# A change to a kernel

A Trainium2 kernel in Tile for eight cores. Each change is traced through the code before it is run; then its result is given, and at the end why.

## The inputs

From the reference program:

~~~python
kernel_name = 'mk_xattn_seq_d1_seqx_r2_51e4e8'
~~~

The reference program's inputs, by name, type and shape, before any split over the cores:

~~~text
x: bfloat16 [4, 2048, 640]
ctx_768: bfloat16 [4, 154, 384]
L0_xattn_Wq: bfloat16 [640, 640]
L0_xattn_Wk: bfloat16 [384, 640]
L0_xattn_Wv: bfloat16 [384, 640]
L0_xattn_Wq_ca: bfloat16 [4, 640]
L0_xattn_Wk_ca: bfloat16 [384, 640]
L0_xattn_Wv_ca: bfloat16 [384, 640]
L0_xattn_Wout: bfloat16 [640, 640]
L0_xattn_b_out: bfloat16 [640]
~~~

## The kernel

This version passes the check below.

~~~python
import ml_dtypes
import numpy as np
from concourse import mybir, bass
from concourse.libnrt import PhysicalAddress, get_dma_mask_from_physical, logical_to_physical_core_id
BATCH = ("core_a", "core_b")
F32 = mybir.dt.float32
BF = mybir.dt.bfloat16
ALU = mybir.AluOpType
AX = mybir.AxisListType
ACTF = mybir.ActivationFunctionType
H, NH, D, SK, CAD, S = 640, 8, 80, 150, 384, 2048
SC = float(1.0 / np.sqrt(80.0))
CQ = 193
PAIRS = [(j, h) for j in range(5) for h in range(NH) if max(128 * j, D * h) < min(128 * j + 128, D * h + D)]
JH = [[h for (jj, h) in PAIRS if jj == j] for j in range(5)]
JOFF = [PAIRS.index((j, JH[j][0])) for j in range(5)]
def input_shard_spec():
    return {"x": (BATCH, None, None), "ctx_768": (BATCH, None, None)}
def _consts():
    p = np.arange(128)
    m = np.zeros((128, 5, 8), np.float32)
    for j in range(5):
        for h in range(8):
            v = 128 * j + p - D * h
            m[:, j, h] = (v >= 0) & (v < D)
    mask2 = np.stack([((p // 4) % 8) == h for h in range(8)], 1).astype(np.float32)
    sel = np.zeros((128, 128), np.float32)
    for t in range(4):
        sel[t] = (p % 4) == t
    cb = np.concatenate([np.eye(128, dtype=np.float32), sel, m.reshape(128, 40), mask2], 1).astype(ml_dtypes.bfloat16)
    idx = np.linspace(0, CAD - 1, S).astype(np.int64)
    e = np.zeros((2, 98, 1024), np.float32)
    for half in range(2):
        for t in range(1024):
            w = t // 512
            c = idx[1024 * half + t] - 191 * half - 95 * w
            e[half, c, t] = 1.0
    return cb, e.astype(ml_dtypes.bfloat16)
def kernel(tc, ins, outs):
    nc = tc.nc
    out = outs[0]
    x, ctx = ins["x"], ins["ctx_768"]
    W = {k: ins["L0_xattn_" + k][:] if k == "b_out" else ins["L0_xattn_" + k][:, :] for k in ("Wq", "Wk", "Wv", "Wq_ca", "Wk_ca", "Wv_ca", "Wout", "b_out")}
    cb, e = _consts()
    grp = np.repeat(np.eye(32, dtype=np.float32), 4, axis=0)
    id_d = nc.inline_tensor(np.concatenate([np.eye(128, dtype=np.float32), grp], 1), name="const_i")
    cb_d = nc.inline_tensor(cb, name="const_b")
    e_d = nc.inline_tensor(e, name="const_e")
    pid = nc.sync.partition_id()
    half = nc.sync.snap(pid % 2)
    big = tc.sbuf_pool(name="big", bufs=1)
    work = tc.sbuf_pool(name="work", bufs=2)
    psA = tc.psum_pool(name="psA", bufs=2)
    psB = tc.psum_pool(name="psB", bufs=3)
    psU = tc.psum_pool(name="psU", bufs=1)
    with big as bp, work as wp, psA as pa, psB as pb, psU as pu:
        T = lambda shape, dt, name: bp.tile(shape, dt, name=name)
        NT = 8
        y = [T([128, H], BF, f"y{i}") for i in range(NT)]
        EN = mybir.EngineType
        early = tc.sbuf_pool(name="early", bufs=1)
        ep = early.__enter__()
        T2 = lambda shape, dt, name: ep.tile(shape, dt, name=name)
        ctx1 = T2([128, CAD], BF, "ctx1")
        ctx2 = T2([26, CAD], BF, "ctx2")
        can = T2([4, CAD], BF, "can")
        wqca = T2([4, H], BF, "wqca")
        cbt = T([128, cb.shape[1]], BF, "cbt")
        et = T([98, 1024], BF, "et")
        xT = T2([128, 5, 1024], BF, "xT")
        wq = T2([128, 5, H], BF, "wq")
        wqT = T2([128, 5, H], BF, "wqT")
        wk = T2([128, 3, 320], BF, "wk")
        wv = T2([128, 3, 320], BF, "wv")
        wkca = T2([128, 3, H], BF, "wkca")
        wvca = T2([128, 3, 320], BF, "wvca")
        wo = T([128, 5, H], BF, "wo")
        xb = T([128, NT, H], BF, "xb")
        bb = T([128, H], BF, "bb")
        wz = T2([128, 512], BF, "wz")
        mine, far = half * 320, 320 - half * 320
        def wload(t, w):
            nc.sync.dma_start(out=t[:], in_=w.rearrange("(k p) f -> p k f", p=128))
        def wcols(t, w, c0, n0=0):
            nc.sync.dma_start(out=t[:, :, n0:n0 + 320], in_=w[:, bass.ds(c0, 320)].rearrange("(k p) f -> p k f", p=128))
        tok0 = [half * 1024, half * 1024 + 512]
        def xtload(g):
            nc.sync.dma_start_transpose(out=xT[:, :, 512 * g:512 * g + 512], in_=x[0, bass.ds(tok0[g], 512), :])
        manual = tc.manual_schedule(engines={EN.PE, EN.Activation, EN.DVE, EN.Pool, EN.SP})
        manual.__enter__()
        idf_t = T([128, 160], F32, "idf")
        idf = idf_t[:, 0:128]
        nc.scalar.dma_start(out=cbt[:], in_=cb_d[:, :])
        nc.scalar.dma_start(out=wqca[:], in_=W["Wq_ca"])
        nc.scalar.dma_start(out=can[:], in_=ctx[0, 150:154, :])
        xtload(0)
        nc.scalar.dma_start(out=ctx1[:], in_=ctx[0, 0:128, :])
        nc.scalar.dma_start(out=ctx2[:], in_=ctx[0, 128:154, :])
        wcols(wq, W["Wq"], mine)
        wcols(wq, W["Wq"], far, 320)
        halfv = nc.vector.snap(nc.vector.partition_id() % 2)
        xtload(1)
        nc.sync.dma_start_transpose(out=wqT[:], in_=W["Wq"])
        wload(wkca, W["Wk_ca"])
        wcols(wk, W["Wk"], mine)
        wcols(wvca, W["Wv_ca"], mine)
        wcols(wv, W["Wv"], mine)
        nc.sync.dma_start(out=et[:], in_=e_d[bass.ds(half, 1), :, :].squeeze(0))
        nc.sync.dma_start(out=idf_t[:], in_=id_d[:, :])
        mask1 = cbt[:, 256:296].rearrange("p (j h) -> p j h", h=8)
        mask2 = cbt[:, 296:304]
        idb = cbt[:, 0:128]
        sel = cbt[0:4, 128:256]
        bank = lambda dt=F32, nm="pb": pb.tile([128, 512 if dt == F32 else 1024], dt, name="pb")
        nc.vector.memset(wz[:], 0.0)
        dummy = wp.tile([128, 1], F32, name="dummy")
        nc.scalar.activation(dummy[:], wz[:, 0:1], ACTF.Exp)
        encT = T2([128, 3, 288], BF, "encT")
        caT = T2([128, 3, 160], BF, "caT")
        xbt = T2([128, 16, 8, 32], BF, "xbt")
        vz = T([128, 10, 160], BF, "vz")
        pp = [T([128, 8, 160], BF, f"pp{i}") for i in range(2)]
        nc.gpsimd.memset(encT[:, :, 144:160], 0.0)
        nc.gpsimd.memset(caT[:], 0.0)
        nc.gpsimd.memset(xbt[:, 0:8], 0.0)
        nc.gpsimd.memset(xbt[:, 0:8, :, 24:25], 1.0)
        nc.gpsimd.memset(vz[:, 0:5], 0.0)
        for t in pp:
            nc.gpsimd.memset(t[:, :, 150:160], 0.0)
        ps = bank()
        for i in range(5):
            nc.tensor.matmul(ps[:], wz[:, 0:128], wz[:], start=True, stop=True)
        ps = bank(BF)
        for j in range(5):
            nc.tensor.transpose(ps[:, 4 * j:4 * j + 4], wqca[:, 128 * j:128 * j + 128], idb[0:4, 0:4])
        wbd = T2([128, 5, 8, 4], BF, "wbd")
        nc.vector.tensor_tensor(
            wbd[:], ps[:, 0:20].rearrange("p (j t) -> p j t", t=4).unsqueeze(2).to_broadcast([128, 5, 8, 4]),
            mask1.unsqueeze(3).to_broadcast([128, 5, 8, 4]), ALU.mult)
        ps = bank()
        nc.tensor.matmul(ps[:, 0:CAD], sel, can[:], start=True, stop=True)
        psca = ps
        cabd = T2([128, 8, CQ], BF, "cabd")
        def cabuild(h0, h1):
            nc.vector.tensor_tensor(
                cabd[:, h0:h1], psca[:, bass.ds(halfv * 191, CQ)].unsqueeze(1).to_broadcast([128, h1 - h0, CQ]),
                mask2[:, h0:h1].unsqueeze(2).to_broadcast([128, h1 - h0, CQ]), ALU.mult)
        cabd2 = cabd[:].rearrange("p h c -> p (h c)")
        mu = T([128, 1], F32, "mu")
        fence = T([128, 2], BF, "fence")
        kp = T([128, 4, 128], BF, "kp")
        kraw = T2([128, 2, 128], F32, "kraw")
        kfar = T2([128, 2, 128], F32, "kfar")
        qT = T([128, 5, 1024], BF, "qT")
        pca = {}
        def enctr():
            ps = bank(BF)
            ps3 = ps[:, 0:480].rearrange("p (k c) -> p k c", c=160)
            for k in range(3):
                nc.tensor.transpose(ps3[:, k, 0:128], ctx1[:, 128 * k:128 * k + 128], idb)
                nc.tensor.transpose(ps3[:, k, 128:154], ctx2[:, 128 * k:128 * k + 128], idb[0:26, 0:26])
            nc.vector.tensor_copy(encT[:, :, 0:150], ps3[:, :, 0:150])
            nc.vector.tensor_copy(caT[:, :, 150:154], ps3[:, :, 150:154])
            nc.vector.tensor_copy(encT[:, :, 160:288], encT[:, :, 0:128])
        def kprime(g):
            ps = bank()
            for k in range(5):
                for q in range(4):
                    nc.tensor.matmul(ps[32 * q:32 * q + 32, 0:128], wbd[:, k].rearrange("p h t -> p (h t)"),
                                     xT[:, k, 512 * g + 128 * q:512 * g + 128 * q + 128],
                                     start=(k == 0), stop=(k == 4), skip_group_check=True)
            if g == 0:
                for k in range(5):
                    for q in range(4):
                        nc.tensor.matmul(ps[32 * q:32 * q + 32, 128:129], wbd[:, k].rearrange("p h t -> p (h t)"),
                                         xT[:, k, 0:1], start=False, stop=(k == 4), skip_group_check=True)
                nc.vector.tensor_scalar(kp[:, g, :], ps[:, 0:128], ps[:, 128:129], SC, op0=ALU.subtract, op1=ALU.mult)
                nc.vector.tensor_copy(mu[:], ps[:, 128:129])
            else:
                nc.vector.tensor_scalar(kp[:, g, :], ps[:, 0:128], mu[:], SC, op0=ALU.subtract, op1=ALU.mult)
            nc.vector.tensor_copy(kraw[:, g, :], ps[:, 0:128])
        def kprime_far():
            nc.vector.tensor_scalar(kp[:, 2:4, :], kfar[:], mu[:], SC, op0=ALU.subtract, op1=ALU.mult)
        def quad(g, hp):
            if hp == 0:
                pca[g] = ep.tile([128, 4, 8 * CQ], BF, name="pca", bufs=3)
            t = pca[g]
            ss = [pa.tile([128, 2, 512], F32, name="s") for _ in range(2)]
            for q in range(4):
                nc.tensor.matmul(ss[q // 2][:, q % 2, 0:2 * CQ], kp[32 * q:32 * q + 32, g, :],
                                 cabd2[32 * q:32 * q + 32, 2 * CQ * hp:2 * CQ * hp + 2 * CQ], start=True, stop=True)
            for a in range(2):
                nc.scalar.activation(t[:, 2 * a:2 * a + 2, 2 * CQ * hp:2 * CQ * hp + 2 * CQ], ss[a][:, :, 0:2 * CQ], ACTF.Exp)
        held = {}
        def qproj(g, m, eng=None, k0=0, k1=5):
            if k0 == 0:
                held[g, m] = bank()
            ps = held[g, m]
            for k in range(k0, k1):
                nc.tensor.matmul(ps[:], wq[:, k, 128 * m:128 * m + 128], xT[:, k, 512 * g:512 * g + 512],
                                 start=(k == 0), stop=(k == 4))
            if k1 < 5:
                return
            if eng is None:
                nc.vector.tensor_copy(qT[:, m, 512 * g:512 * g + 512], ps[:])
            else:
                nc.scalar.copy(qT[:, m, 512 * g:512 * g + 512], ps[:])
        u = pu.tile([128, 512], F32, name="u")
        def xbproj(g):
            for a in range(2):
                ps = bank()
                p4 = ps[:].rearrange("p (t h x) -> p t h x", t=2, h=8)
                for t in range(2):
                    kt = 4 * g + 2 * a + t
                    for j in range(5):
                        n = len(JH[j])
                        nc.tensor.matmul(p4[:, t, JH[j][0]:JH[j][0] + n, 0:24], xT[:, j, 128 * kt:128 * kt + 128],
                                         bbk[:, JOFF[j]:JOFF[j] + n, :],
                                         start=(t == 0 and j == 0), stop=(j == 4), skip_group_check=True)
                nc.vector.tensor_copy(xbt[:, 4 * g + 2 * a:4 * g + 2 * a + 2, :, 0:24], p4[:, :, :, 0:24])
        def capv(g):
            for q in range(4):
                kt = 4 * g + q
                for h in range(8):
                    r = 32 * (h % 4)
                    nc.tensor.matmul(u[r:r + 32, CQ * (h // 4):CQ * (h // 4) + CQ], xbt[:, kt, h, :],
                                     pca[g][:, q, CQ * h:CQ * h + CQ],
                                     start=(kt == 0 and h < 4), stop=(kt == 15), skip_group_check=True)
        qd = tc.dram_tile([H, 512], BF, name="qd")
        qh = T([80, 8, 1024], BF, "qh")
        kh = T([80, 8, SK], BF, "kh")
        kT = T2([128, 3, SK], BF, "kT")
        def qmap():
            nc.sync.dma_start(out=qd[:, :].rearrange("(j p) t -> p j t", p=128), in_=qT[:, :, 0:512])
            nc.sync.dma_start(out=qh[:, :, 0:512], in_=qd[:, :].rearrange("(h d) t -> d h t", d=80))
        def remap(dst, src, j, heads):
            for h in heads:
                lo, hi = max(128 * j, D * h), min(128 * j + 128, D * h + D)
                nc.sync.dma_start(out=dst(h)[lo - D * h:hi - D * h], in_=src(j)[lo - 128 * j:hi - 128 * j])
        def qmap1(j):
            remap(lambda h: qh[:, h, 512:1024], lambda j: qT[:, j, 512:1024], j, JH[j])
        def kproj():
            ps = bank()
            for j in range(3):
                m = 128 if j < 2 else 64
                for k in range(3):
                    nc.tensor.matmul(ps[0:m, SK * j:SK * j + SK], wk[:, k, 128 * j:128 * j + m], encT[:, k, 0:SK],
                                     start=(j == 0 and k == 0), stop=(k == 2), skip_group_check=True)
            nc.vector.tensor_scalar_mul(kT[:, 0:2, :].rearrange("p j c -> p (j c)"), ps[:, 0:2 * SK], SC)
            nc.vector.tensor_scalar_mul(kT[0:64, 2, :], ps[0:64, 2 * SK:3 * SK], SC)
            for j in range(3):
                remap(lambda h: kh[:, h, :], lambda j: kT[:, j, :], j, [h for h in JH[j] if h < 4])
        k2 = T([128, 5, 4], F32, "k2")
        k2d = T([128, 5, 3], F32, "k2d")
        k2b = T([128, 5, 8, 3], BF, "k2b")
        bbk = T([128, 12, 24], BF, "bbk")
        def k2proj():
            ps = bank()
            pk = ps[:, 0:20].rearrange("p (j t) -> p j t", t=4)
            for j in range(5):
                for k in range(3):
                    nc.tensor.matmul(pk[:, j, :], wkca[:, k, 128 * j:128 * j + 128], caT[:, k, 150:154],
                                     start=(j == 0 and k == 0), stop=(k == 2), skip_group_check=True)
            nc.vector.tensor_scalar_mul(k2[:], pk, SC)
            nc.vector.tensor_tensor(k2d[:], k2[:, :, 0:3], k2[:, :, 3:4].to_broadcast([128, 5, 3]), ALU.subtract)
            nc.vector.tensor_tensor(k2b[:], k2d[:].unsqueeze(2).to_broadcast([128, 5, 8, 3]),
                                    mask1.unsqueeze(3).to_broadcast([128, 5, 8, 3]), ALU.mult)
        def bproj():
            ps = bank()
            pbm = ps[:, 0:120].rearrange("p (j x) -> p j x", x=24)
            for jo in range(5):
                for j in range(5):
                    nc.tensor.matmul(pbm[:, jo, :], wqT[:, j, 128 * jo:128 * jo + 128], k2b[:, j].rearrange("p h t -> p (h t)"),
                                     start=(jo == 0 and j == 0), stop=(j == 4), skip_group_check=True)
            for j in range(5):
                n = len(JH[j])
                nc.vector.tensor_tensor(
                    bbk[:, JOFF[j]:JOFF[j] + n, :], pbm[:, j, :].unsqueeze(1).to_broadcast([128, n, 24]),
                    mask1[:, j, JH[j][0]:JH[j][0] + n].unsqueeze(2).to_broadcast([128, n, 24]), ALU.mult)
        VC = [sorted({(128 * c) // 160, (128 * c + 127) // 160}) for c in range(10)]
        def vproj(cs, eng):
            ps = bank()
            off, cps = 0, []
            for c in cs:
                n = 80 * len(VC[c])
                st = (128 * c) % 160
                h0 = VC[c][0]
                for k in range(3):
                    nc.tensor.matmul(ps[:, off:off + n], encT[:, k, st:st + 128], wv[:, k, 80 * h0:80 * h0 + n],
                                     start=(c == cs[0] and k == 0), stop=(k == 2), skip_group_check=True)
                split = 160 - st if st else 128
                for i, h in enumerate(VC[c]):
                    lo, hi = (0, min(split, 128)) if i == 0 else (split, 128)
                    r = lo
                    while r < hi:
                        step = min(hi - r, {0: 128, 32: 32, 64: 64, 96: 32}[r])
                        cps.append((r, step, c, 80 * i, off + 80 * i))
                        r += step
                off += n
            for r, step, c, o, po in cps:
                if eng == "act":
                    nc.scalar.copy(vz[r:r + step, c, o:o + 80], ps[r:r + step, po:po + 80])
                else:
                    nc.vector.tensor_copy(vz[r:r + step, c, o:o + 80], ps[r:r + step, po:po + 80])
        v2 = T([128, 4, 80], BF, "v2")
        def v2proj():
            ps = bank()
            for k in range(3):
                nc.tensor.matmul(ps[:, 0:320], caT[:, k, 26:154], wvca[:, k, :], start=(k == 0), stop=(k == 2))
            nc.vector.tensor_copy(v2[96:128].rearrange("p h d -> p (h d)"), ps[96:128, 0:320])
        def v2place():
            for h in range(4):
                c, r = divmod(160 * h + 150, 128)
                nc.sync.dma_start(out=vz[r:r + 4, c, 0:80], in_=v2[124:128, h, :])
        def warm(n):
            ps = bank()
            for i in range(n):
                nc.tensor.matmul(ps[:], wz[:, 0:128], wz[:], start=True, stop=True)
        p2e = T([128, NT, 8, 4], F32, "p2e")
        s4 = T([98, 2, 8, 4], F32, "s4")
        nc.vector.memset(s4[:], 0.0)
        def expand(w):
            ps = bank()
            for i in range(4):
                nc.tensor.matmul(ps[:, 32 * i:32 * i + 32], et[:, 512 * w + 128 * i:512 * w + 128 * i + 128], p2[:, w, :],
                                 start=(i == 0), stop=True, skip_group_check=True)
            p3 = ps[:, 0:128].rearrange("p (i x) -> p i x", x=32)
            for a in range(2):
                o = halfv * 16 if a == 0 else 16 - halfv * 16
                nc.vector.tensor_copy(p2e[:, 4 * w:4 * w + 4, 4 * a:4 * a + 4, :].rearrange("p i h t -> p i (h t)"), p3[:, :, bass.ds(o, 16)])
        st = {}
        def score(i, a, now=True):
            tk = slice(128 * i, 128 * i + 128)
            if a == 0:
                st[i] = dict(nm=wp.tile([128, 8], F32, name="nm"), l=wp.tile([128, 8], F32, name="l"), rl=wp.tile([128, 8], F32, name="rl"),
                             PT=wp.tile([128, 10, 128], BF, name="PT"), O=wp.tile([128, 8, 80], BF, name="O"), OT=wp.tile([128, 5, 128], BF, name="OT"))
            nm, l = st[i]["nm"], st[i]["l"]
            s = pa.tile([128, 2, 512], F32, name="s")
            for k in range(4):
                nc.tensor.matmul(s[:, k // 2, SK * (k % 2):SK * (k % 2) + SK], qh[:, 4 * a + k, tk], kh[:, 4 * a + k, :],
                                 start=(k % 2 == 0), stop=(k % 2 == 1), skip_group_check=True)
            st[i][a] = s
            if now:
                rowmax(i, a)
        def rowmax(i, a):
            nc.vector.tensor_reduce(st[i]["nm"][:, 4 * a:4 * a + 4], st[i][a][:, :, 0:300].rearrange("p b (h k) -> p b h k", k=SK),
                                    AX.X, ALU.max, negate=True)
        def expo(i, a):
            P, nm, l, s = pp[i % 2], st[i]["nm"], st[i]["l"], st[i][a]
            for k in range(4):
                h = 4 * a + k
                nc.scalar.activation(P[:, h, 0:SK], s[:, k // 2, SK * (k % 2):SK * (k % 2) + SK], ACTF.Exp,
                                     bias=nm[:, h:h + 1], accum_out=l[:, h:h + 1])
        def pca_(i, a):
            P, l = pp[i % 2], st[i]["l"]
            hs = slice(4 * a, 4 * a + 4)
            nc.gpsimd.tensor_tensor(P[:, hs, 150:154], p2e[:, i, hs, :], l[:, hs].unsqueeze(2).to_broadcast([128, 4, 4]), ALU.mult)
        def xbadd(i):
            nc.gpsimd.tensor_tensor(xb[:, i, :], xb[:, i, :], bb[:], ALU.add)
        def ptr(i, a):
            PT = st[i]["PT"]
            Pf = pp[i % 2][:].rearrange("p h k -> p (h k)")
            ps = bank(BF)
            for c in range(5):
                cc_ = 5 * a + c
                nc.tensor.transpose(ps[:, 128 * c:128 * c + 128], Pf[:, 128 * cc_:128 * cc_ + 128], idb)
            if a:
                nc.vector.reciprocal(st[i]["rl"][:], st[i]["l"][:])
                nc.vector.tensor_copy(PT[:, 5:10, :].rearrange("p c t -> p (c t)"), ps[:, 0:640])
            else:
                nc.scalar.copy(PT[:, 0:5, :].rearrange("p c t -> p (c t)"), ps[:, 0:640])
        def pv(i, a):
            PT, O, rl, l = st[i]["PT"], st[i]["O"], st[i]["rl"], st[i]["l"]
            ps = bank()
            for c in range(5 * a, 5 * a + 5):
                n = 80 * len(VC[c])
                o = 80 * (VC[c][0] - 4 * a)
                nc.tensor.matmul(ps[:, o:o + n], PT[:, c, :], vz[:, c, 0:n], start=(c == 5 * a), stop=(c == 5 * a + 4), skip_group_check=True)
            nc.vector.tensor_tensor(O[:, 4 * a:4 * a + 4, :], ps[:, 0:320].rearrange("p (h d) -> p h d", d=80),
                                    rl[:, 4 * a:4 * a + 4].unsqueeze(2).to_broadcast([128, 4, 80]), ALU.mult)
        def otr(i):
            O, OT = st[i]["O"], st[i]["OT"]
            Of = O[:].rearrange("p h d -> p (h d)")
            ps, p2_ = bank(BF), pu.tile([128, 1024], BF, name="u")
            for j in range(5):
                o = p2_[:, 128 * (j - 3):128 * (j - 3) + 128] if j >= 3 else ps[:, 128 * j:128 * j + 128]
                nc.tensor.transpose(o, Of[:, 128 * j:128 * j + 128], idb)
            nc.vector.tensor_copy(OT[:, 0:3, :].rearrange("p c t -> p (c t)"), ps[:, 0:384])
            nc.scalar.copy(OT[:, 3:5, :].rearrange("p c t -> p (c t)"), p2_[:, 0:256])
        def wout(i, a):
            OT = st[i]["OT"]
            ps = pu.tile([128, 512], F32, name="u") if a else bank()
            for j in range(5):
                nc.tensor.matmul(ps[:, 0:320], OT[:, j, :], wo[:, j, 320 * a:320 * a + 320], start=(j == 0), stop=(j == 4))
            nc.vector.tensor_tensor(y[i][:, 320 * a:320 * a + 320], ps[:, 0:320], xb[:, i, 320 * a:320 * a + 320], ALU.add)
        LIMIT = 60.0
        camax = T2([128, 1], F32, "camax")
        kmax = T2([128, 1], F32, "kmax")
        okf = T2([1, 2], F32, "okf")
        oki = T2([1, 1], mybir.dt.int32, "oki")
        def guard():
            nc.vector.tensor_reduce(kmax[:], kp[:].rearrange("p g k -> p (g k)"), AX.X, ALU.max, apply_absolute_value=True)
            nc.vector.tensor_tensor(kmax[:], kmax[:], camax[:], ALU.mult)
        def guard2():
            ps = bank()
            nc.tensor.matmul(ps[0:1, 0:32], kmax[:], idf_t[:, 128:160], start=True, stop=True)
            nc.vector.tensor_reduce(okf[:, 0:1], ps[0:1, 0:32], AX.X, ALU.max)
            nc.vector.tensor_scalar(oki[:], okf[:, 0:1], LIMIT, None, op0=ALU.is_le)
        mx4 = T2([98, 4], F32, "mx4")
        mx1 = T2([98, 1], F32, "mx1")
        nmB = T2([98, 2, 128], BF, "nmB")
        pex = T2([128, CQ], BF, "pex")
        cah = T2([128, CQ], BF, "cah")
        kpg = T2([128, 128], BF, "kpg")
        xbh = T2([128, 4, 32], BF, "xbh")
        def exact(tp):
            tph = tp[0:98, :].rearrange("p (w h x) -> p w h x", w=2, h=8)
            with tc.For_i(0, 8) as h:
                nc.vector.tensor_copy(cah[:], cabd[:, bass.ds(h, 1), :].squeeze(1))
                for w in range(2):
                    for q in range(4):
                        ps = bank()
                        nc.tensor.matmul(ps[0:98, :], cah[32 * q:32 * q + 32, 95 * w:95 * w + 98],
                                         kp[32 * q:32 * q + 32].rearrange("p g k -> p (g k)"), start=True, stop=True)
                        nc.vector.tensor_reduce(mx4[:, q:q + 1], ps[0:98, :], AX.X, ALU.max)
                    nc.vector.tensor_reduce(mx1[:], mx4[:], AX.X, ALU.max, negate=True)
                    nc.vector.tensor_copy(nmB[:, w, :], mx1[:].to_broadcast([98, 128]))
                acc = bank()
                nc.tensor.matmul(acc[0:98, 0:64], wz[:, 0:98], wz[:, 0:64], start=True, stop=False, skip_group_check=True)
                with tc.For_i(0, 4) as g:
                    nc.vector.tensor_copy(kpg[:], kp[:, bass.ds(g, 1), :].squeeze(1))
                    nc.vector.tensor_copy(xbh[:], xbt[:, bass.ds(g * 4, 4), bass.ds(h, 1), :].squeeze(2))
                    for q in range(4):
                        ps = bank()
                        nc.tensor.matmul(ps[:, 0:CQ], kpg[32 * q:32 * q + 32, :], cah[32 * q:32 * q + 32, :],
                                         start=True, stop=False, skip_group_check=True)
                        nc.tensor.matmul(ps[:, 0:98], nmB[:, 0, :], idb[0:98, 0:98], start=False, stop=False, skip_group_check=True)
                        nc.tensor.matmul(ps[:, 98:CQ], nmB[:, 1, :], idb[0:98, 3:98], start=False, stop=True, skip_group_check=True)
                        nc.scalar.activation(pex[:], ps[:, 0:CQ], ACTF.Exp)
                        for w in range(2):
                            nc.tensor.matmul(acc[0:98, 32 * w:32 * w + 32], pex[:, 95 * w:95 * w + 98], xbh[:, q, :],
                                             start=False, stop=False, skip_group_check=True)
                nc.vector.tensor_copy(tph[:, :, bass.ds(h, 1), :].squeeze(2), acc[0:98, 0:64].rearrange("p (w x) -> p w x", w=2))
        cabuild(0, 2)
        warm(2)
        kprime(0)
        warm(1)
        quad(0, 0)
        cabuild(2, 4)
        cabuild(4, 6)
        cabuild(6, 8)
        nc.vector.tensor_reduce(camax[:], psca[:, 0:CAD], AX.X, ALU.max, apply_absolute_value=True)
        enctr()
        qproj(0, 0, None, 0, 3)
        quad(0, 1)
        qproj(0, 0, None, 3, 5)
        qproj(0, 1, None, 0, 3)
        quad(0, 2)
        qproj(0, 1, None, 3, 5)
        qproj(0, 2, None, 0, 3)
        quad(0, 3)
        kprime(1)
        nc.gpsimd.tensor_copy(fence[:, 0:1], xT[:, 4, 1023:1024])
        nc.gpsimd.tensor_copy(fence[:, 1:2], wqT[:, 4, 639:640])
        with tc.collective(replica_groups=[list(range(8))], shared_outs=[kfar[:], xbt[:, 8:16], kh[:, 4:8, :], vz[:, 5:10, :]],
                           sems=4, stream="swap") as cx:
            def swap(dst, src, sem):
                for arm in tc.SwitchCoreId([EN.Pool], n=512):
                    rank = arm.logical % 8
                    tgt = logical_to_physical_core_id(arm.logical - rank + (rank ^ 1), arm.node_id_4, trn_type="TRN2")
                    pa_ = PhysicalAddress.from_phys(tgt)
                    cx.remote_dma(dst, src, remote_sem=sem, pid=pa_.pnc, routing_id=pa_.rid,
                                  dma_engine_mask=get_dma_mask_from_physical(arm.pa.phys, tgt))
            swap(kfar[:], kraw[:], cx.sems[0])
            cx.wait_inc(cx.sems[0], 16, acquire=[kfar[:]])
            qproj(0, 2, None, 3, 5)
            quad(1, 0)
            qproj(0, 3)
            quad(1, 1)
            qproj(0, 4)
            qmap()
            quad(1, 2)
            k2proj()
            kproj()
            quad(1, 3)
            kprime_far()
            bproj()
            vproj((3, 4), "dve")
            quad(2, 0)
            xbproj(0)
            v2proj()
            quad(2, 1)
            xbproj(1)
            swap(kh[:, 4:8, :], kh[:, 0:4, :], cx.sems[2])
            swap(xbt[:, 8:16], xbt[:, 0:8], cx.sems[1])
            vproj((0, 1, 2), "dve")
            v2place()
            quad(2, 2)
            guard()
            capv(0)
            quad(2, 3)
            swap(vz[:, 5:10, :], vz[:, 0:5, :], cx.sems[3])
            cx.wait_inc(cx.sems[1], 16, acquire=[xbt[:, 8:16]])
            cx.wait_inc(cx.sems[2], 16, acquire=[kh[:, 4:8, :]])
            cx.wait_inc(cx.sems[3], 16, acquire=[vz[:, 5:10, :]])
            qproj(1, 0)
            qmap1(0)
            nc.sync.dma_start(out=xb[:], in_=x[0, bass.ds(half * 1024, 1024), :].rearrange("(t p) f -> p t f", p=128))
            nc.sync.dma_start(out=bb[:], in_=W["b_out"].partition_broadcast(128))
            nc.sync.dma_start(out=wo[:, 0:2, :], in_=W["Wout"][bass.ds(mine, 256), :].rearrange("(k p) f -> p k f", p=128))
            nc.sync.dma_start(out=wo[0:64, 2, :], in_=W["Wout"][bass.ds(mine + 256, 64), :])
            nc.sync.dma_start(out=wo[64:128, 2, :], in_=W["Wout"][bass.ds(far, 64), :])
            nc.sync.dma_start(out=wo[:, 3:5, :], in_=W["Wout"][bass.ds(far + 64, 256), :].rearrange("(k p) f -> p k f", p=128))
            quad(3, 0)
            guard2()
            capv(1)
            quad(3, 1)
            qproj(1, 1)
            qmap1(1)
            ok = nc.values_load(oki[:], engines=[EN.PE, EN.Activation, EN.DVE, EN.Pool, EN.SP], skip_runtime_bounds_check_because="0/1 flag, only compared")
            quad(3, 2)
            qproj(1, 2)
            qmap1(2)
            xbadd(0)
            xbadd(1)
            quad(3, 3)
            capv(2)
        score(0, 0)
        capv(3)
        us = T2([128, 2, 2, 98], F32, "us")
        rl2 = T([98, 2, 8], F32, "rl2")
        prod = T2([98, 2, 8, 24], F32, "prod")
        m2 = T([98, 2, 8], F32, "m2")
        e4 = T([98, 2, 8, 4], F32, "e4")
        l2 = T([98, 2, 8], F32, "l2")
        p2 = T([98, 2, 32], BF, "p2")
        tp = pu.tile([128, 512], F32, name="u")
        tv = tp[0:98, :].rearrange("p (w h x) -> p w h x", w=2, h=8)
        def soft1(w):
            nc.vector.reciprocal(rl2[:, w], tv[:, w, :, 24])
            nc.vector.tensor_tensor(prod[:, w], tv[:, w, :, 0:24], rl2[:, w].unsqueeze(2).to_broadcast([98, 8, 24]), ALU.mult)
            nc.vector.tensor_reduce(s4[:, w, :, 0:3], prod[:, w].rearrange("p h (y t) -> p y t h", t=3), AX.X, ALU.add)
            nc.vector.tensor_reduce(m2[:, w], s4[:, w], AX.X, ALU.max)
            nc.vector.tensor_tensor(e4[:, w], s4[:, w], m2[:, w].unsqueeze(2).to_broadcast([98, 8, 4]), ALU.subtract)
        def soft2(w):
            nc.scalar.activation(e4[:, w], e4[:, w], ACTF.Exp)
        def soft3(w):
            nc.vector.tensor_reduce(l2[:, w], e4[:, w], AX.X, ALU.add)
            nc.vector.reciprocal(l2[:, w], l2[:, w])
            nc.vector.tensor_tensor(p2[:, w].rearrange("p (h t) -> p h t", t=4), e4[:, w], l2[:, w].unsqueeze(2).to_broadcast([98, 8, 4]), ALU.mult)
        uw = u[:, 0:2 * CQ].rearrange("p (a c) -> p a c", a=2)
        for w in range(2):
            nc.scalar.copy(us[:, w], uw[:, :, 95 * w:95 * w + 98])
        expo(0, 0)
        score(0, 1)
        for w in range(2):
            for a in range(2):
                nc.tensor.transpose(tp[0:98, 256 * w + 128 * a:256 * w + 128 * a + 128], us[:, w, a, :], idf)
        with tc.If(ok >= 1, preferred_fallthrough_block=False) as safe:
            pass
        with safe.Else():
            exact(tp)
        soft1(0)
        qproj(1, 3, "act")
        qmap1(3)
        soft2(0)
        expo(0, 1)
        soft3(0)
        score(1, 0, False)
        qproj(1, 4, None, 0, 3)
        expand(0)
        qproj(1, 4, None, 3, 5)
        qmap1(4)
        pca_(0, 0)
        pca_(0, 1)
        rowmax(1, 0)
        ptr(0, 0)
        ptr(0, 1)
        expo(1, 0)
        pca_(1, 0)
        score(1, 1)
        soft1(1)
        soft2(1)
        expo(1, 1)
        pca_(1, 1)
        pv(0, 0)
        pv(0, 1)
        soft3(1)
        expand(1)
        early.__exit__(None, None, None)
        late = tc.sbuf_pool(name="late", bufs=1)
        lp = late.__enter__()
        evA = [lp.tile([128, 3, H], BF, name=f"evA{i}") for i in range(NT)]
        evB = [lp.tile([128, 4, H], BF, name=f"evB{i}") for i in range(NT)]
        ov = out.rearrange("b (h t p) f -> p t (b h) f", h=2, p=128)
        with tc.collective(replica_groups=[list(range(8))], shared_outs=[t[:] for t in evA + evB], sems=2 * NT) as cc:
            def send(i, c0, c1, sA, sB):
                for arm in tc.SwitchCoreId([EN.Pool], n=512):
                    rank = arm.logical % 8
                    tgt = logical_to_physical_core_id(arm.logical - rank, arm.node_id_4, trn_type="TRN2")
                    pa_ = PhysicalAddress.from_phys(tgt)
                    if rank == 0:
                        if i == 0:
                            cc.wait_entry_barrier(synchronizes=[t[:] for t in evA + evB])
                        cc.wait_inc(sA, 3 * 16, acquire=[evA[i][:, :, c0:c1]])
                        cc.wait_inc(sB, 4 * 8, acquire=[evB[i][:, :, c0:c1]])
                    else:
                        dst = evA[i][:, rank - 1, c0:c1] if rank < 4 else evB[i][:, rank - 4, c0:c1]
                        cc.remote_dma(dst, y[i][:, c0:c1], remote_sem=sA if rank < 4 else sB, pid=pa_.pnc, routing_id=pa_.rid,
                                      dma_engine_mask=get_dma_mask_from_physical(arm.pa.phys, tgt))
                nc.sync.dma_start(out=ov[:, i, 0, c0:c1], in_=y[i][:, c0:c1], cond=(pid == 0))
                nc.sync.dma_start(out=ov[:, i, 1:4, c0:c1], in_=evA[i][:, :, c0:c1], cond=(pid == 0))
                nc.sync.dma_start(out=ov[:, i, 4:8, c0:c1], in_=evB[i][:, :, c0:c1], cond=(pid == 0))
            for i in range(1, NT + 1):
                n = i + 1 < NT
                if n:
                    score(i + 1, 0)
                if i < NT:
                    ptr(i, 0)
                otr(i - 1)
                if i < NT:
                    ptr(i, 1)
                if n:
                    expo(i + 1, 0)
                    pca_(i + 1, 0)
                    score(i + 1, 1)
                    expo(i + 1, 1)
                    pca_(i + 1, 1)
                    xbadd(i + 1)
                if i < NT:
                    pv(i, 0)
                wout(i - 1, 0)
                if i < NT:
                    pv(i, 1)
                wout(i - 1, 1)
                send(i - 1, 0, 640, cc.sems[2 * i - 2], cc.sems[2 * i - 1])
        manual.__exit__(None, None, None)
        late.__exit__(None, None, None)
~~~

## The check

Each version is built for the chip and then run in the instruction-level simulator with its race detector on. The run must end, and the outputs must be finite and agree with the reference within bounds. A version can fail by a data race, a semaphore race, a deadlock, NaN or inf, wrong values, a read of memory that it has not written, or a refusal by the build. The simulator fills memory that was never written with NaN and refuses most reads of bytes that still belong to an earlier tile. Tile gives a tile its slot at its first write; tiles of one tag take their slots in the order in which the code first writes them, while other ready work may be reordered; a deadlock over slots is found when the kernel is built.

## Change 1, to the kernel above

~~~diff
--- before.py
+++ after.py
@@ -199,8 +199,10 @@
             for k in range(k0, k1):
                 nc.tensor.matmul(ps[:], wq[:, k, 128 * m:128 * m + 128], xT[:, k, 512 * g:512 * g + 512],
                                  start=(k == 0), stop=(k == 4))
-            if k1 < 5:
-                return
+            if k1 == 5 and eng != "later":
+                qevac(g, m, eng)
+        def qevac(g, m, eng=None):
+            ps = held[g, m]
             if eng is None:
                 nc.vector.tensor_copy(qT[:, m, 512 * g:512 * g + 512], ps[:])
             else:
@@ -345,9 +347,9 @@
         def rowmax(i, a):
             nc.vector.tensor_reduce(st[i]["nm"][:, 4 * a:4 * a + 4], st[i][a][:, :, 0:300].rearrange("p b (h k) -> p b h k", k=SK),
                                     AX.X, ALU.max, negate=True)
-        def expo(i, a):
+        def expo(i, a, k0=0, k1=4):
             P, nm, l, s = pp[i % 2], st[i]["nm"], st[i]["l"], st[i][a]
-            for k in range(4):
+            for k in range(k0, k1):
                 h = 4 * a + k
                 nc.scalar.activation(P[:, h, 0:SK], s[:, k // 2, SK * (k % 2):SK * (k % 2) + SK], ACTF.Exp,
                                      bias=nm[:, h:h + 1], accum_out=l[:, h:h + 1])
@@ -415,23 +417,22 @@
         xbh = T2([128, 4, 32], BF, "xbh")
         def exact(tp):
             tph = tp[0:98, :].rearrange("p (w h x) -> p w h x", w=2, h=8)
+            sx = pa.tile([128, 2, 512], F32, name="s")
+            ps, acc = sx[:, 0, :], sx[:, 1, :]
             with tc.For_i(0, 8) as h:
                 nc.vector.tensor_copy(cah[:], cabd[:, bass.ds(h, 1), :].squeeze(1))
                 for w in range(2):
                     for q in range(4):
-                        ps = bank()
                         nc.tensor.matmul(ps[0:98, :], cah[32 * q:32 * q + 32, 95 * w:95 * w + 98],
                                          kp[32 * q:32 * q + 32].rearrange("p g k -> p (g k)"), start=True, stop=True)
                         nc.vector.tensor_reduce(mx4[:, q:q + 1], ps[0:98, :], AX.X, ALU.max)
                     nc.vector.tensor_reduce(mx1[:], mx4[:], AX.X, ALU.max, negate=True)
                     nc.vector.tensor_copy(nmB[:, w, :], mx1[:].to_broadcast([98, 128]))
-                acc = bank()
                 nc.tensor.matmul(acc[0:98, 0:64], wz[:, 0:98], wz[:, 0:64], start=True, stop=False, skip_group_check=True)
                 with tc.For_i(0, 4) as g:
                     nc.vector.tensor_copy(kpg[:], kp[:, bass.ds(g, 1), :].squeeze(1))
                     nc.vector.tensor_copy(xbh[:], xbt[:, bass.ds(g * 4, 4), bass.ds(h, 1), :].squeeze(2))
                     for q in range(4):
-                        ps = bank()
                         nc.tensor.matmul(ps[:, 0:CQ], kpg[32 * q:32 * q + 32, :], cah[32 * q:32 * q + 32, :],
                                          start=True, stop=False, skip_group_check=True)
                         nc.tensor.matmul(ps[:, 0:98], nmB[:, 0, :], idb[0:98, 0:98], start=False, stop=False, skip_group_check=True)
@@ -536,23 +537,30 @@
         p2 = T([98, 2, 32], BF, "p2")
         tp = pu.tile([128, 512], F32, name="u")
         tv = tp[0:98, :].rearrange("p (w h x) -> p w h x", w=2, h=8)
-        def soft1(w):
+        def s_rl(w):
             nc.vector.reciprocal(rl2[:, w], tv[:, w, :, 24])
+        def s_prod(w):
             nc.vector.tensor_tensor(prod[:, w], tv[:, w, :, 0:24], rl2[:, w].unsqueeze(2).to_broadcast([98, 8, 24]), ALU.mult)
+        def s_sum(w):
             nc.vector.tensor_reduce(s4[:, w, :, 0:3], prod[:, w].rearrange("p h (y t) -> p y t h", t=3), AX.X, ALU.add)
+        def s_max(w):
             nc.vector.tensor_reduce(m2[:, w], s4[:, w], AX.X, ALU.max)
+        def s_sub(w):
             nc.vector.tensor_tensor(e4[:, w], s4[:, w], m2[:, w].unsqueeze(2).to_broadcast([98, 8, 4]), ALU.subtract)
-        def soft2(w):
+        def s_exp(w):
             nc.scalar.activation(e4[:, w], e4[:, w], ACTF.Exp)
-        def soft3(w):
+        def s_l(w):
             nc.vector.tensor_reduce(l2[:, w], e4[:, w], AX.X, ALU.add)
+        def s_rec(w):
             nc.vector.reciprocal(l2[:, w], l2[:, w])
+        def s_p2(w):
             nc.vector.tensor_tensor(p2[:, w].rearrange("p (h t) -> p h t", t=4), e4[:, w], l2[:, w].unsqueeze(2).to_broadcast([98, 8, 4]), ALU.mult)
         uw = u[:, 0:2 * CQ].rearrange("p (a c) -> p a c", a=2)
         for w in range(2):
             nc.scalar.copy(us[:, w], uw[:, :, 95 * w:95 * w + 98])
         expo(0, 0)
         score(0, 1)
+        qproj(1, 4, "later", 0, 2)
         for w in range(2):
             for a in range(2):
                 nc.tensor.transpose(tp[0:98, 256 * w + 128 * a:256 * w + 128 * a + 128], us[:, w, a, :], idf)
@@ -560,32 +568,47 @@
             pass
         with safe.Else():
             exact(tp)
-        soft1(0)
-        qproj(1, 3, "act")
+        s_rl(0)
+        s_rl(1)
+        s_prod(0)
+        s_prod(1)
+        s_sum(0)
+        s_max(0)
+        s_sub(0)
+        expo(0, 1, 0, 2)
+        s_exp(0)
+        s_sum(1)
+        expo(0, 1, 2, 4)
+        s_l(0)
+        s_max(1)
+        s_rec(0)
+        s_sub(1)
+        s_p2(0)
+        qproj(1, 3, "later")
+        qproj(1, 4, "later", 2, 5)
+        expand(0)
+        s_exp(1)
+        qevac(1, 3, "act")
         qmap1(3)
-        soft2(0)
-        expo(0, 1)
-        soft3(0)
         score(1, 0, False)
-        qproj(1, 4, None, 0, 3)
-        expand(0)
-        qproj(1, 4, None, 3, 5)
-        qmap1(4)
+        score(1, 1, False)
         pca_(0, 0)
         pca_(0, 1)
         rowmax(1, 0)
+        qevac(1, 4, "act")
+        qmap1(4)
         ptr(0, 0)
+        expo(1, 0)
         ptr(0, 1)
-        expo(1, 0)
+        s_l(1)
+        rowmax(1, 1)
+        s_rec(1)
+        s_p2(1)
         pca_(1, 0)
-        score(1, 1)
-        soft1(1)
-        soft2(1)
         expo(1, 1)
         pca_(1, 1)
         pv(0, 0)
         pv(0, 1)
-        soft3(1)
         expand(1)
         early.__exit__(None, None, None)
         late = tc.sbuf_pool(name="late", bufs=1)
~~~

### Trace

1. Hunks in order.
 - `qproj`/`qevac`: evacuation of `held[g, m]` (tag "pb", psB, 3 slots of one bank) is split off; `"later"` suppresses it.
 - `expo`: head range `k0, k1`.
 - `exact`: `ps` and `acc` become the halves of one psA tile "s" ([128,2,512] F32, two banks) instead of "pb" banks.
 - `soft1..3`: cut into nine functions over `rl2`, `prod`, `s4`, `m2`, `e4`, `l2`, `p2`; `qproj(1, 4, "later", 0, 2)` goes before the `tp` transposes.
 - Tail: new order of the small softmax, `qproj(1,3)`/`(1,4)`, scores, exps and transposes.

2. `qproj` callers. `qproj(0, 0, None, 0, 3)` has k1=3, so `if k1 == 5 and eng != "later"` is false, as the old early return was. `qproj(0, 0, None, 3, 5)` keeps the held bank because k0=3, and evacuates on DVE. `qproj(0, 3)` has k0=0 and k1=5: allocate, five matmuls, evacuate. `qevac` is a closure bound before any call runs, and it sets its own `ps = held[g, m]`.
 For (1,4) the first call runs k=0,1 with start at k=0, and the second runs k=2,3,4 with stop at k=4. Does anything clear that bank between the parts? The PE work between them goes to `tp` (psU), to `sx` (psA) in the Else, and to `held[1,3]`, another psB slot. The Trainium skill's PSUM page confines a first matmul's clear to its own 2 KiB bank, so the partial sum in `held[1,4]` survives.

3. psB slots through the tail. Before it, `qproj(1,0)`, `guard2`, `qproj(1,1)` and `qproj(1,2)` are all evacuated or reduced by DVE. First writes then run: `held[1,4]`, `held[1,3]`, `expand(0)`, `ptr(0,0)`, `ptr(0,1)`, `pv(0,0)`, `pv(0,1)`, `expand(1)`. The first three fill all three slots. The fourth, `ptr(0,0)`, needs one back.
 Before it the code has `qevac(1, 3, "act")`, the two DVE copies of `expand(0)` and `qevac(1, 4, "act")`. Can any of these wait on a PE instruction at or after `ptr(0,0)`? `qevac(1,3)` waits on its matmuls and on ACT's earlier `s_exp(1)`; that needs DVE's `s_sub(1)`, which comes from `tp` data. `expand(0)`'s copies need PE's expand matmuls, ahead of `ptr(0,0)`. No cycle forms. Later tiles each follow evacuations written earlier.
 Would the old `exact` have starved here? With `held[1,4]` live there would have been two psB slots left; the new `exact` takes none.

4. psA slots. `score(0,0)` takes one, `score(0,1)` the other; `sx` is third. Its slot comes from `score(0,0)`, whose readers `rowmax(0,0)` and `expo(0, 0)` both stand before the If. `score(1,0)` and `score(1,1)` are fourth and fifth: they need `sx` gone and `expo(0,1)` finished. Both halves, `expo(0, 1, 0, 2)` and `expo(0, 1, 2, 4)`, precede them in ACT's order, and the Else has ended. In the main loop `score(2, 0)` needs `expo(1,0)`, also earlier.
 On the path that skips the Else, does `score(1,0)` still follow `expo(0,0)`'s read of the same banks? PE's `expand(0)` reads `p2`, written by `s_p2(0)` after `s_l(0)`, which waits on `s_exp(0)`; ACT queues that after `expo(0,0)`, and the skill's PSUM page calls ACT's queue strict FIFO. The chain is closed even without a direct wait.

5. Inside `exact`. `ps = sx[:, 0, :]` is [128,512] F32, bank one; `acc = sx[:, 1, :]` is bank two. For w=0, q=0 the matmul writes `ps[0:98, :]` and DVE reduces it; q=1 overwrites with start=True after that read, a WAR that Tile tracks. At h=0 `acc` is zeroed by a start=True matmul of zeros over 64 columns, so later `start=False` matmuls add. In g=0..3, `ps[:, 0:CQ]` gets start=True, then two corrections. That start clears bits only in bank one, so `acc` is untouched. At h=7 the last copy to `tph` is followed by the back-edge machinery. Single buffering costs only time. First write inside a loop of a tile made outside it also holds for `cah` and `kpg`.

6. Small softmax, DVE order: `s_rl(0)`, `s_rl(1)`, `s_prod(0)`, `s_prod(1)`, `s_sum(0)`, `s_max(0)`, `s_sub(0)`, `s_sum(1)`, `s_max(1)`, with `s_l(0)`, `s_rec(0)`, `s_p2(0)` mixed in. For w=0: rl2, prod, s4, m2, e4, exp, l2, reciprocal, p2, in that order. For w=1: `s_sub(1)` precedes `s_exp(1)`, which precedes `s_l(1)`, `s_rec(1)`, `s_p2(1)`, and `expand(1)` follows. `s4[..., 3]` was zeroed by the memset. Could w=1 spoil w=0? Every line indexes `[:, w]`, so the bytes are disjoint.

7. ACT order against DVE: `expo(0,1,0,2)`, `s_exp(0)`, `expo(0,1,2,4)`, `s_exp(1)`, `qevac(1,3)`, `qevac(1,4)`, the `ptr(0,0)` copy, `expo(1,0)`, `expo(1,1)`. `expo(0,1)` uses `nm[:, 4:8]` from the `rowmax` inside `score(0, 1)`. `s_exp(1)` needs `s_sub(1)`; ahead of that on DVE stands `s_rec(0)`, needing `s_l(0)` and so `s_exp(0)`, already earlier on ACT. `expo(1,0)` needs `rowmax(1,0)` and `expo(1,1)` needs `rowmax(1,1)`, behind DVE's `s_l(1)`, which waits only on `s_exp(1)`. `ptr(0,1)`'s DVE copy waits on PE transposes, which wait on Pool's `pca_(0,1)`. That needs `expand(0)` and `expo(0,1)`, both earlier. No loop.

8. Missing maxima or data? `score(1, 0, False)` and `score(1, 1, False)` each get their `rowmax`, before their `expo`. `pca_(0,*)` reads `p2e[:, 0]` and `pca_(1,*)` reads `p2e[:, 1]`; `expand(0)` writes i=0..3. i=4 onward comes after `expand(1)`. `qmap1(3)` follows `qevac(1,3)`, `qmap1(4)` follows `qevac(1,4)`, and `qh[:, :, 512:1024]` is read first at i=4.

9. Early-pool tiles (`us`, `prod`, `xT`, `wq`) have all uses before `early.__exit__`. An ACT copy from PSUM into bf16 SBUF is legal, and DVE's operands in the changed lines start at partition 0.

10. Weighing. Riskiest access: `score(1,0)` reusing the "s" slot that `sx` and `score(0,0)` shared across the If. It is closed by `expo(0, 0)` ahead of the If and by the chain through `s_exp(0)` to `expand(0)`. How the builder handles a rotating tile first written inside an Else loop is not printed, which leaves some doubt. No fault was found; the forecast is a pass.

Verdict before the run: it passes the check (chance of passing: 86 in 100).

### Result

The version passed the check.

## Why change 1 passed

A near version deadlocked:

~~~text
concourse.bass_interp.DeadlockException: Deadlock detected!
Tile pb_2924 (needed by I-2910, BassTileConditionalBlock from kernel.py::568) is waiting for a slot of tag 'pb' (without tag= or offset=, a tile's tag is its name) of pool 'psB' (bufs=3); only 1 of that tag's slots is held (by pb_2903), but this control-flow block can't start until as many are free as its body uses.
If the tiles on a line above must be live at the same time, raise bufs= for their tag or give some of them another tag.
Core 0, ins I-2997, InstReciprocal from kernel.py::542 deadlocked waiting for instruction I-2996, InstTensorCopy from kernel.py::445 to complete in instruction I-2997
[cut]
~~~

From that version to this one:

~~~diff
--- before.py
+++ after.py
@@ -418,9 +418,10 @@
         def exact(tp):
             tph = tp[0:98, :].rearrange("p (w h x) -> p w h x", w=2, h=8)
+            sx = pa.tile([128, 2, 512], F32, name="s")
+            ps, acc = sx[:, 0, :], sx[:, 1, :]
             with tc.For_i(0, 8) as h:
                 nc.vector.tensor_copy(cah[:], cabd[:, bass.ds(h, 1), :].squeeze(1))
                 for w in range(2):
                     for q in range(4):
-                        ps = bank()
                         nc.tensor.matmul(ps[0:98, :], cah[32 * q:32 * q + 32, 95 * w:95 * w + 98],
                                          kp[32 * q:32 * q + 32].rearrange("p g k -> p (g k)"), start=True, stop=True)
@@ -428,5 +429,4 @@
                     nc.vector.tensor_reduce(mx1[:], mx4[:], AX.X, ALU.max, negate=True)
                     nc.vector.tensor_copy(nmB[:, w, :], mx1[:].to_broadcast([98, 128]))
-                acc = bank()
                 nc.tensor.matmul(acc[0:98, 0:64], wz[:, 0:98], wz[:, 0:64], start=True, stop=False, skip_group_check=True)
                 with tc.For_i(0, 4) as g:
@@ -434,5 +434,4 @@
                     nc.vector.tensor_copy(xbh[:], xbt[:, bass.ds(g * 4, 4), bass.ds(h, 1), :].squeeze(2))
                     for q in range(4):
-                        ps = bank()
                         nc.tensor.matmul(ps[:, 0:CQ], kpg[32 * q:32 * q + 32, :], cah[32 * q:32 * q + 32, :],
                                          start=True, stop=False, skip_group_check=True)
~~~

The easiest break was slots at the If. `qproj(1, 4, "later", 0, 2)` now stands before it, so `held[1,4]` keeps one of psB's 3 "pb" slots until `qevac(1, 4, "act")`, after the block.

The near version still took `ps = bank()`, `acc = bank()` and a second `ps = bank()` inside `exact`. Its message gives the rule: a control-flow block "can't start until as many are free as its body uses". One slot was held, by pb_2903 (likely `held[1,4]`). Two were free and the block still could not start, so its body counted as using all three. The evacuation that would free the slot is written behind the block, and on core 0 the InstReciprocal (likely `s_rl`) waited for a copy, likely the one into `tph`.

In the passing version `sx = pa.tile([128, 2, 512], F32, name="s")` supplies both banks, so the body uses no "pb" slot and one of psA's two "s" slots. That one is free: `score(0,0)`'s readers, its `rowmax` and `expo(0, 0)`, are written before the If, while `score(0,1)` keeps the other slot. In the kernel before the change no "pb" tile was live across the If: `qproj(1, 3, "act")` and both parts of `qproj(1,4)` stood after it.

The trace in hindsight. Step 4 decided it: `sx` gets `score(0,0)`'s slot because `expo(0, 0)` precedes the If. Step 3 met the other half, that `exact` now takes no psB slot. It asked whether the old `exact` would have starved and counted two slots left, but gave no answer; the message does: two were not enough, because the block needs its whole body's slots before it starts.

Step 5's remark on first writes inside a loop leaned on `cah` and `kpg`, and step 10 left open a rotating tile first written inside the Else. The pass settles that the build and simulator accept it here. It does not show that the Else arm was executed, and it says nothing of a chip (not run).

To carry over. When a PSUM tile is made live across an If under `manual_schedule`, count the slots of its tag that the tiles first written in the block's whole body use and check that this many are free before the block, with every release they depend on written ahead of it.
